# Attention mixed through an adjacency matrix, with residual and layer norm

A Trainium2 kernel in raw Bass, and a series of changes to it. Each change is traced through the code, then its result is given.

The kernel runs eight batches on hand-written instruction streams for the sync, tensor, scalar, vector and gpsimd engines, ordered only by semaphores. In the first two batches the tensor engine also forms adjacency times x in eight groups: each group of adj_raw is loaded into one of two slots, rounded by the scalar engine into adj_high, and the remainder is subtracted into adj_low, by the vector engine for group 0 and by gpsimd for groups 1 to 7. Scores go to two PSUM buffers, the vector engine takes maxima, and the scalar engine writes exponentials and their sums. Each batch's ax is divided by those sums into ax_scaled, aggregated with probs, mixed with the value weights, added to x and normalized. Batches 0 to 3 run in hardware loops, and the last batch has its own semaphores and a path split in halves.

## The reference

~~~python
import numpy as np
import jax
import jax.numpy as jnp
def _softmax(x, axis=-1):
    return jax.nn.softmax(x, axis=axis)
def _gelu(x):
    return jax.nn.gelu(x, approximate=True)
def _silu(x):
    return jax.nn.silu(x)
def _sigmoid(x):
    return jax.nn.sigmoid(x)
def _layernorm(x, axis=-1, eps=1e-05):
    m = jnp.mean(x, axis=axis, keepdims=True)
    v = jnp.var(x, axis=axis, keepdims=True)
    return (x - m) / jnp.sqrt(v + eps)
def _scatter_add(tgt, idx, src, axis=0):
    return tgt.at[idx].add(src)
def _segment_sum(src, seg, n):
    return jax.ops.segment_sum(src, seg, n)
kernel_name = 'mk_adj_resnorm_d1_adj_r2_9a4d7a'
def setup_inputs(seed: int=0):
    np.random.seed(seed)
    _w = jnp.asarray
    def _rec_inputs():
        import jax
        import jax.numpy as jnp
        _gk = jax.random.key(seed)
        x = -0.0005207 + 1.001 * jax.random.normal(jax.random.fold_in(_gk, 1), (8, 1024, 64), jnp.float32)
        _a = jax.random.bernoulli(jax.random.fold_in(_gk, 2), 0.0078125, (1024, 1024))
        _a = jnp.logical_or(_a, jnp.swapaxes(_a, -1, -2))
        _a = jnp.logical_or(_a, jnp.eye(1024, dtype=bool))
        _af = _a.astype(jnp.float32)
        _af = _af * jax.random.uniform(jax.random.fold_in(_gk, 3), (1024, 1024), jnp.float32, 0.05, 1)
        adj = _af
        return (x, adj)
    x, adj = _rec_inputs()
    def _L0_gnn_setup():
        import jax, jax.numpy as jnp
        import numpy as np
        B, N, C_IN, C_OUT = (16, 1024, 64, 64)
        key = jax.random.key(seed)
        ks = jax.random.split(key, 7)
        scale = 1.0 / np.sqrt(C_IN)
        return {'x': jax.random.normal(ks[0], (B, N, C_IN), dtype=jnp.float32), 'adj': jax.random.uniform(ks[1], (N, N), dtype=jnp.float32), 'Wq': jax.random.normal(ks[2], (C_OUT, C_IN), dtype=jnp.float32) * scale, 'bq': jax.random.normal(ks[3], (C_OUT,), dtype=jnp.float32) * scale, 'Wk': jax.random.normal(ks[4], (C_OUT, C_IN), dtype=jnp.float32) * scale, 'bk': jax.random.normal(ks[5], (C_OUT,), dtype=jnp.float32) * scale, 'Wv': jax.random.normal(ks[6], (C_OUT, C_IN), dtype=jnp.float32) * scale}
    _L0_gnn_all = _L0_gnn_setup()
    _L0_gnn_in = {k: v for k, v in _L0_gnn_all.items() if k in ('Wq', 'bq', 'Wk', 'bk', 'Wv')}
    del _L0_gnn_all
    return {'x': x, 'adj': adj, 'L0_gnn_Wq': _L0_gnn_in['Wq'], 'L0_gnn_bq': _L0_gnn_in['bq'], 'L0_gnn_Wk': _L0_gnn_in['Wk'], 'L0_gnn_bk': _L0_gnn_in['bk'], 'L0_gnn_Wv': _L0_gnn_in['Wv']}
def reference(x, adj, L0_gnn_Wq, L0_gnn_bq, L0_gnn_Wk, L0_gnn_bk, L0_gnn_Wv):
    import jax
    import jax.numpy as jnp
    def _L0_gnn_ref(x, adj, Wq, bq, Wk, bk, Wv):
        import jax, jax.numpy as jnp
        import numpy as np
        B, N, C_IN, C_OUT = (16, 1024, 64, 64)
        Q = jnp.einsum('bnc,oc->bno', x, Wq) + bq
        K = jnp.einsum('bnc,oc->bno', x, Wk) + bk
        V = jnp.einsum('bnc,oc->bno', x, Wv)
        score = jnp.einsum('bnc,bmc->bnm', Q, K)
        score = jax.nn.softmax(score, axis=1)
        score = jnp.einsum('bnm,mc->bnc', score, adj)
        out = jnp.einsum('bnm,bmc->bnc', score, V)
        return out
    x = _layernorm(x + _L0_gnn_ref(x, adj, L0_gnn_Wq, L0_gnn_bq, L0_gnn_Wk, L0_gnn_bk, L0_gnn_Wv), axis=-1)
    return x
_drawn_inputs = setup_inputs
def setup_inputs(seed=0):
    import zlib
    import numpy as np
    out = dict(_drawn_inputs(seed))
    spreads = {}
    factors = {}
    for name, (base, spread) in spreads.items():
        noise = np.random.default_rng([zlib.crc32(name.encode()), seed]).standard_normal(out[name].shape)
        drawn = base * np.exp(spread * noise) if base else spread * noise
        out[name] = jnp.asarray(drawn.astype(out[name].dtype))
    for name, factor in factors.items():
        out[name] = (out[name] * factor).astype(out[name].dtype)
    return out
~~~

## The kernel

This version passes the check below.

~~~python
from contextlib import ExitStack
import concourse.bass as bass
from concourse import mybir
F32 = mybir.dt.float32
F32R = mybir.dt.float32r
ALU = mybir.AluOpType
ACT = mybir.ActivationFunctionType
AX_X = mybir.AxisListType.X
B, N, C = 8, 1024, 64
P = 128
NCH = N // P
BANK = 512
HALVES = N // BANK
STEPS = NCH // 2
EPS = 1e-5
SCORE_BUFS = 2
Y_BANKS = 2
RAW_ADJ = 2
ADJ_BUFS = 2
HEAD = 2
LOOPED = B - HEAD - 2
LAST = B - 1
HALF_K = NCH // HALVES
def bits(ap):
    return ap.bitcast(F32)
def gnn_resnorm_kernel(nc: bass.Bass, xT, xn, adjT, w_all, out):
    ctx = ExitStack()
    with ctx:
        def sb(name, shape, dt=F32):
            return ctx.enter_context(nc.sbuf_tensor(name, shape, dt))
        def pb(name, shape):
            return ctx.enter_context(nc.psum_tensor(name, shape, F32))
        def sem(name):
            return ctx.enter_context(nc.semaphore(name))
        weights = sb("weights", [P, 2 * P + 1])
        w_raw = weights[:, 0:P]
        wv = weights[:, P:2 * P]
        bias = weights[:, 2 * P:2 * P + 1]
        w_high = sb("w_high", [P, P], F32R)
        w_low = sb("w_low", [P, P], F32R)
        x_raw = sb("x_raw", [P, N])
        x_split = sb("x_split", [P, N], F32R)
        q_high = sb("q_high", [P, 2, N], F32R)
        q_low = sb("q_low", [P, 2, N], F32R)
        k_split = sb("k_split", [P, 2, N], F32R)
        x_nodes = sb("x_nodes", [P, NCH, B * C])
        xn_high = sb("xn_high", [P, NCH, B * C], F32R)
        xn_low = sb("xn_low", [P, NCH, B * C], F32R)
        adj_raw = sb("adj_raw", [P, RAW_ADJ, NCH * P])
        adj_high = sb("adj_high", [P, ADJ_BUFS, NCH * P], F32R)
        adj_low = sb("adj_low", [P, ADJ_BUFS, NCH * P], F32R)
        ax = sb("ax", [P, NCH, B * C])
        ax_scaled = sb("ax_scaled", [P, 2, NCH, C])
        probs = sb("probs", [P, 2, NCH, N])
        neg_max = sb("neg_max", [P, 2, NCH])
        sums = sb("sums", [P, 2, NCH])
        recip = sb("recip", [P, 2, NCH])
        agg = sb("agg", [P, N])
        y = sb("y", [P, NCH, C])
        cent = sb("cent", [P, NCH, C])
        normed = sb("normed", [P, NCH, C])
        stats = sb("stats", [P, NCH, 6])
        moments = sb("moments", [P, NCH, 2])
        var_eps = sb("var_eps", [P, NCH])
        rstd = sb("rstd", [P, NCH])
        neg_half = sb("neg_half", [P, NCH])
        start_mark = sb("start_mark", [P, 16])
        scores = [pb(f"scores{i}", [P, N]) for i in range(SCORE_BUFS)]
        acc = pb("acc", [P, N])
        misc = pb("misc", [P, N])
        xn_split = [sem(f"xn_split{i}") for i in range(4)]
        first_adj_split = sem("first_adj_split")
        last_divided = sem("last_divided")
        last_aggregated = [sem(f"last_aggregated{i}") for i in range(HALVES)]
        last_copied = [sem(f"last_copied{i}") for i in range(HALVES)]
        last_mixed = [sem(f"last_mixed{i}") for i in range(HALVES)]
        last_added = [sem(f"last_added{i}") for i in range(HALVES)]
        last_stats = [sem(f"last_stats{i}") for i in range(HALVES)]
        last_moments = [sem(f"last_moments{i}") for i in range(HALVES)]
        last_var = [sem(f"last_var{i}") for i in range(HALVES)]
        last_deviation = [sem(f"last_deviation{i}") for i in range(HALVES)]
        last_rstd = [sem(f"last_rstd{i}") for i in range(HALVES)]
        last_centered = [sem(f"last_centered{i}") for i in range(HALVES)]
        last_normalized = [sem(f"last_normalized{i}") for i in range(HALVES)]
        w_landed = sem("w_landed")
        x_landed = sem("x_landed")
        xn_landed = [sem(f"xn_landed{i}") for i in range(4)]
        adj_landed = [sem(f"adj_landed{i}") for i in range(RAW_ADJ)]
        q_doubled = [sem(f"q_doubled{i}") for i in range(2)]
        out_stored = sem("out_stored")
        projected = sem("projected")
        scores_ready = sem("scores_ready")
        ax_ready = sem("ax_ready")
        aggregated = sem("aggregated")
        mixed = sem("mixed")
        w_rounded = sem("w_rounded")
        x_rounded = sem("x_rounded")
        xn_rounded = [sem(f"xn_rounded{i}") for i in range(4)]
        adj_rounded = sem("adj_rounded")
        q_rounded = sem("q_rounded")
        k_rounded = sem("k_rounded")
        exp_done = sem("exp_done")
        agg_copied = sem("agg_copied")
        w_split = sem("w_split")
        q_split = sem("q_split")
        k_split_done = sem("k_split_done")
        max_done = sem("max_done")
        ax_copied = sem("ax_copied")
        recip_done = sem("recip_done")
        residual_added = sem("residual_added")
        stats_done = sem("stats_done")
        moments_done = sem("moments_done")
        var_done = sem("var_done")
        rstd_done = sem("rstd_done")
        constant_set = sem("constant_set")
        x_split_done = sem("x_split_done")
        adj_split = sem("adj_split")
        ax_divided = sem("ax_divided")
        centered = sem("centered")
        normalized = sem("normalized")
        XN_PARTS = len(xn_landed)
        XN_K = NCH // XN_PARTS
        FROM_ONE = (k_split_done, residual_added, agg_copied, scores_ready, mixed, centered,
                    aggregated, normalized, out_stored)
        def after(count):
            return count + 1
        def exp_count(batch, chunks):
            return batch * NCH + (chunks + SCORE_BUFS)
        def ax_count(group):
            return group + (1 + Y_BANKS)
        def half_k(h):
            return slice(h * HALF_K, (h + 1) * HALF_K)
        block = ctx.enter_context(nc.Block())
        @block.sync
        def _(sp):
            def load_x(batch):
                for half in range(2):
                    sp.dma_start(x_raw[half * C:(half + 1) * C, :], xT[batch]).then_inc(x_landed, 16)
            def load_adj(j):
                if j == RAW_ADJ:
                    sp.wait_ge(first_adj_split, 1)
                if j > RAW_ADJ:
                    sp.wait_ge(adj_split, j - RAW_ADJ)
                sp.dma_start(adj_raw[:, j % RAW_ADJ, :], adjT[j]).then_inc(adj_landed[j % RAW_ADJ], 16)
            load_x(0)
            load_adj(0)
            for part in range(XN_PARTS):
                ks = slice(part * XN_K, (part + 1) * XN_K)
                sp.dma_start(x_nodes[:, ks, :], xn[:, ks, :]).then_inc(xn_landed[part], 16)
            def double_q(batch, par):
                sp.wait_ge(q_rounded, batch * HALVES + HALVES)
                sp.dma_start(bits(q_high[C:P, par, :]), bits(q_high[0:C, par, :])).then_inc(q_doubled[par], 16)
                sp.wait_ge(q_split, batch * HALVES + HALVES)
                sp.dma_start(bits(q_low[C:P, par, :]), bits(q_low[0:C, par, :])).then_inc(q_doubled[par], 16)
            load_adj(1)
            double_q(0, 0)
            sp.wait_ge(x_split_done, 1)
            load_x(1)
            load_adj(2)
            sp.wait_ge(x_split_done, 2)
            load_x(2)
            double_q(1, 1)
            for j in range(3, 6):
                load_adj(j)
            sp.wait_ge(x_split_done, 3)
            load_x(3)
            load_adj(6)
            double_q(2, 0)
            load_adj(7)
            def store(b):
                sp.wait_ge(normalized, after(b + 1))
                sp.dma_start(out[b], normed[:, :, :]).then_inc(out_stored, 16)
            with sp.Fori(0, LOOPED // 2) as i:
                for par in range(2):
                    b = i * 2 + par
                    sp.wait_ge(x_split_done, b + HEAD + 2)
                    load_x(b + HEAD + 2)
                    double_q(b + HEAD + 1, 1 - par)
                    store(b)
            for b in range(LOOPED, LAST):
                if b + HEAD + 1 < B:
                    double_q(b + HEAD + 1, 1 - b % 2)
                store(b)
            for h in range(HALVES):
                sp.wait_ge(last_normalized[h], 1)
                sp.dma_start(out[LAST][:, h * HALF_K * C:(h + 1) * HALF_K * C],
                             normed[:, half_k(h), :]).then_inc(out_stored, 16)
            sp.wait_ge(out_stored, after(16 * (LAST + HALVES)))
        @block.tensor
        def _(pe):
            def project(batch):
                pe.wait_ge(x_split_done, batch + 1)
                pe.wait_ge(k_split_done, after(batch * HALVES))
                for h in range(HALVES):
                    cols = slice(h * BANK, (h + 1) * BANK)
                    nc.tensor.matmul(misc[:, cols], w_high[:, :], x_split[:, cols],
                                     start=True, stop=False)
                    nc.tensor.matmul(misc[:, cols], w_low[:, :], x_split[:, cols],
                                     start=False, stop=True).then_inc(projected, 1)
            def score(batch, par, u):
                if u == 0:
                    pe.wait_ge(q_doubled[par], (batch - par) * 16 + 32)
                    pe.wait_ge(k_split_done, after(batch * HALVES + HALVES))
                for s in range(2):
                    j = 2 * u + s
                    pe.wait_ge(exp_done, exp_count(batch, j + 1 - SCORE_BUFS))
                    for h in range(HALVES):
                        cols = slice(h * BANK, (h + 1) * BANK)
                        keys = k_split[:, par, j * P:(j + 1) * P]
                        nc.tensor.matmul(scores[s][:, cols], keys, q_high[:, par, cols],
                                         start=True, stop=False)
                        last = nc.tensor.matmul(scores[s][:, cols], keys, q_low[:, par, cols],
                                                start=False, stop=True)
                    last.then_inc(scores_ready, 1)
            def adj_times_x(group, u):
                if group == 0:
                    pe.wait_ge(first_adj_split, 1)
                else:
                    pe.wait_ge(adj_split, group)
                pe.wait_ge(ax_copied, group + 1)
                rows = acc[:, (u % Y_BANKS) * BANK:(u % Y_BANKS + 1) * BANK]
                a, b = adj_high[:, u % ADJ_BUFS, :], adj_low[:, u % ADJ_BUFS, :]
                for k in range(NCH):
                    if group == 0 and k % XN_K == 0:
                        pe.wait_ge(xn_split[k // XN_K], 1)
                    ms = slice(k * P, (k + 1) * P)
                    nc.tensor.matmul(rows, a[:, ms], xn_high[:, k, :], start=(k == 0), stop=False)
                    nc.tensor.matmul(rows, a[:, ms], xn_low[:, k, :], start=False, stop=False)
                    last = nc.tensor.matmul(rows, b[:, ms], xn_high[:, k, :], start=False,
                                            stop=(k == NCH - 1))
                last.then_inc(ax_ready, 1)
            def aggregate(b, par, u, into):
                if u == 0:
                    if into is acc:
                        pe.wait_ge(ax_divided, b + 1)
                    else:
                        pe.wait_ge(last_divided, 1)
                    pe.wait_ge(exp_done, exp_count(b, NCH))
                    if into is acc:
                        pe.wait_ge(agg_copied, after(b))
                for h in range(HALVES):
                    for s in range(2):
                        last = nc.tensor.matmul(
                            into[s * C:(s + 1) * C, h * BANK:(h + 1) * BANK],
                            ax_scaled[:, par, 2 * u + s, :],
                            probs[:, par, 2 * u + s, h * BANK:(h + 1) * BANK],
                            start=(u == 0), stop=(u == STEPS - 1))
                    if into is not acc and u == STEPS - 1:
                        last.then_inc(last_aggregated[h], 1)
                if into is acc:
                    last.then_inc(aggregated, 1)
            def mix(ks, done):
                for k in ks:
                    last = nc.tensor.matmul(misc[:, k * P:(k + 1) * P], agg[:, k * P:(k + 1) * P],
                                            wv, start=True, stop=True)
                last.then_inc(done, 1)
            pe.wait_ge(w_split, 1)
            project(0)
            for b in range(HEAD):
                for u in range(STEPS):
                    adj_times_x(b * STEPS + u, u)
                    if u == 0:
                        project(b + 1)
                    score(b, b, u)
            pe.wait_ge(ax_copied, ax_count(NCH - 1))
            def batch(b, par, scoring, projecting):
                for u in range(STEPS):
                    aggregate(b, par, u, acc)
                    if projecting and u == 0:
                        pe.wait_ge(residual_added, after(b))
                        project(b + HEAD + 1)
                    if scoring:
                        score(b + HEAD, par, u)
                if projecting:
                    pe.wait_ge(k_split_done, after((b + HEAD + 2) * HALVES))
                else:
                    pe.wait_ge(residual_added, after(b))
                pe.wait_ge(agg_copied, after(b + 1))
                mix(range(NCH), mixed)
            with pe.Fori(0, LOOPED // 2) as i:
                for par in range(2):
                    batch(i * 2 + par, par, True, True)
            for b in range(LOOPED, LAST - 1):
                batch(b, b % 2, b + HEAD < B, b + HEAD + 1 < B)
            for u in range(STEPS):
                aggregate(LAST - 1, (LAST - 1) % 2, u, acc)
            for u in range(STEPS):
                aggregate(LAST, LAST % 2, u, scores[0])
                if u == 1:
                    pe.wait_ge(residual_added, after(LAST - 1))
                    pe.wait_ge(agg_copied, after(LAST))
                    mix(range(NCH), mixed)
            pe.wait_ge(residual_added, after(LAST))
            for h in range(HALVES):
                pe.wait_ge(last_copied[h], 1)
                mix(range(h * HALF_K, (h + 1) * HALF_K), last_mixed[h])
        @block.scalar
        def _(act):
            act.dma_start(weights[:, :], w_all).then_inc(w_landed, 16)
            def round_x(batch):
                act.wait_ge(x_landed, batch * 32 + 32)
                if not isinstance(batch, int) or batch > 0:
                    act.wait_ge(projected, batch * HALVES)
                nc.scalar.activation(x_split[:, :], x_raw[:, :], ACT.Copy).then_inc(x_rounded, 1)
            def round_q(batch, par):
                for h in range(HALVES):
                    cols = slice(h * BANK, (h + 1) * BANK)
                    act.wait_ge(projected, batch * HALVES + (h + 1))
                    if not isinstance(batch, int) or batch > 1:
                        act.wait_ge(scores_ready, after((batch - 1) * NCH))
                    nc.scalar.activation(q_high[0:C, par, cols], misc[0:C, cols], ACT.Identity,
                                         bias=bias[0:C, :]).then_inc(q_rounded, 1)
            def round_k(batch, par):
                for h in range(HALVES):
                    cols = slice(h * BANK, (h + 1) * BANK)
                    act.wait_ge(projected, batch * HALVES + (h + 1))
                    nc.scalar.activation(k_split[C:P, par, cols], misc[C:P, cols], ACT.Identity,
                                         bias=bias[C:P, :]).then_inc(k_rounded, 1)
            def round_xn(part):
                act.wait_ge(xn_landed[part], 16)
                ks = slice(part * XN_K, (part + 1) * XN_K)
                nc.scalar.activation(xn_high[:, ks, :], x_nodes[:, ks, :], ACT.Copy).then_inc(xn_rounded[part], 1)
            def round_adj(group):
                act.wait_ge(adj_landed[group % RAW_ADJ], 16 * (group // RAW_ADJ + 1))
                act.wait_ge(ax_copied, group + 1)
                nc.scalar.activation(adj_high[:, group % ADJ_BUFS, :], adj_raw[:, group % RAW_ADJ, :],
                                     ACT.Copy).then_inc(adj_rounded, 1)
            def exps(batch, par, u, aggregating=None):
                if aggregating is not None:
                    act.wait_ge(aggregated, after(aggregating * STEPS + (u + 1)))
                for s in range(2):
                    j = 2 * u + s
                    act.wait_ge(max_done, batch * NCH + (j + 1))
                    nc.scalar.activation(probs[:, par, j, :], scores[s][:, :], ACT.Exp,
                                         bias=neg_max[:, par, j:j + 1],
                                         accum_out=sums[:, par, j:j + 1]).then_inc(exp_done, 1)
            act.wait_ge(w_landed, 16)
            nc.scalar.activation(w_high[:, :], w_raw, ACT.Copy).then_inc(w_rounded, 1)
            round_x(0)
            round_adj(0)
            round_xn(0)
            round_q(0, 0)
            round_xn(2)
            round_xn(3)
            round_k(0, 0)
            round_adj(1)
            round_x(1)
            for b in range(HEAD):
                for u in range(STEPS):
                    if b * STEPS + u + 2 < NCH:
                        round_adj(b * STEPS + u + 2)
                    if u == 0:
                        round_q(b + 1, (b + 1) % 2)
                    if u == 1:
                        round_k(b + 1, (b + 1) % 2)
                    if u == 2:
                        round_x(b + 2)
                    exps(b, b, u)
            def batch(b, par, scoring, projecting, splitting):
                for u in range(STEPS):
                    if u == STEPS - 1:
                        act.wait_ge(aggregated, after(b * STEPS + STEPS))
                        act.wait_ge(mixed, after(b))
                        nc.scalar.activation(agg[:, :], acc[:, :], ACT.Copy).then_inc(agg_copied, 1)
                    if projecting and u == 0:
                        round_q(b + HEAD + 1, 1 - par)
                    if projecting and u == 1:
                        round_k(b + HEAD + 1, 1 - par)
                    if splitting and u == 3:
                        round_x(b + HEAD + 2)
                    if scoring:
                        exps(b + HEAD, par, u, b)
            with act.Fori(0, LOOPED // 2) as i:
                for par in range(2):
                    batch(i * 2 + par, par, True, True, True)
            for b in range(LOOPED, LAST):
                batch(b, b % 2, b + HEAD < B, b + HEAD + 1 < B, b + HEAD + 2 < B)
            act.wait_ge(last_aggregated[0], 1)
            act.wait_ge(mixed, after(LAST))
            nc.scalar.activation(agg[:, 0:BANK], scores[0][:, 0:BANK], ACT.Copy).then_inc(last_copied[0], 1)
            for h in range(HALVES):
                act.wait_ge(last_var[h], 1)
                nc.scalar.activation(rstd[:, half_k(h)], var_eps[:, half_k(h)],
                                     ACT.Sqrt).then_inc(last_deviation[h], 1)
        @block.vector
        def _(dve):
            starts = [exp_done] * SCORE_BUFS + [ax_copied] * Y_BANKS + list(FROM_ONE)
            for n, semaphore in enumerate(starts):
                nc.vector.memset(start_mark[:, n:n + 1], 0.0).then_inc(semaphore, 1)
            def split_q(batch, par):
                for h in range(HALVES):
                    cols = slice(h * BANK, (h + 1) * BANK)
                    dve.wait_ge(q_rounded, batch * HALVES + (h + 1))
                    nc.vector.scalar_tensor_tensor(
                        out=q_low[0:C, par, cols], in0=misc[0:C, cols], scalar=bias[0:C, :],
                        in1=bits(q_high[0:C, par, cols]), op0=ALU.add, op1=ALU.subtract).then_inc(q_split, 1)
            def split_k(batch, par):
                for h in range(HALVES):
                    cols = slice(h * BANK, (h + 1) * BANK)
                    dve.wait_ge(k_rounded, batch * HALVES + (h + 1))
                    nc.vector.scalar_tensor_tensor(
                        out=k_split[0:C, par, cols], in0=misc[C:P, cols], scalar=bias[C:P, :],
                        in1=bits(k_split[C:P, par, cols]), op0=ALU.add, op1=ALU.subtract).then_inc(k_split_done, 1)
            def maxima(batch, par, u):
                for s in range(2):
                    j = 2 * u + s
                    dve.wait_ge(scores_ready, after(batch * NCH + (j + 1)))
                    nc.vector.tensor_reduce(neg_max[:, par, j:j + 1], scores[s][:, :], AX_X, ALU.max,
                                            negate=True).then_inc(max_done, 1)
            def reciprocals(batch, par):
                dve.wait_ge(exp_done, exp_count(batch, NCH))
                nc.vector.reciprocal(recip[:, par, :], sums[:, par, :]).then_inc(recip_done, 1)
            def residual_and_moments(b):
                dve.wait_ge(mixed, after(b + 1))
                dve.wait_ge(centered, after(b))
                nc.vector.tensor_tensor(y[:, :, :], misc[:, :].rearrange("p (k c) -> p k c", k=NCH)[:, :, 0:C],
                                        x_nodes[:, :, bass.ds(b * C, C)], ALU.add).then_inc(residual_added, 1)
                dve.wait_ge(residual_added, after(b + 1))
                for k in range(NCH):
                    last = nc.vector.bn_stats(stats[:, k, :], y[:, k, :])
                last.then_inc(stats_done, 1)
                dve.wait_ge(stats_done, b + 1)
                nc.vector.memset(start_mark[:, 0:1], 0.0)
                for k in range(NCH):
                    last = nc.vector.bn_aggr(moments[:, k, :], stats[:, k, :])
                last.then_inc(moments_done, 1)
                dve.wait_ge(moments_done, b + 1)
                dve.wait_ge(normalized, after(b))
                nc.vector.tensor_scalar(var_eps[:, :], moments[:, :, 1], EPS, None, ALU.add).then_inc(var_done, 1)
            def split_x(batch):
                dve.wait_ge(x_rounded, batch + 1)
                nc.vector.tensor_tensor(x_split[C:P, :], x_raw[C:P, :], bits(x_split[C:P, :]),
                                        ALU.subtract).then_inc(x_split_done, 1)
            def split_xn(part):
                ks = slice(part * XN_K, (part + 1) * XN_K)
                dve.wait_ge(xn_rounded[part], 1)
                nc.vector.tensor_tensor(xn_low[:, ks, :], x_nodes[:, ks, :], bits(xn_high[:, ks, :]),
                                        ALU.subtract).then_inc(xn_split[part], 1)
            dve.wait_ge(w_rounded, 1)
            nc.vector.tensor_tensor(w_low[:, :], w_raw, bits(w_high[:, :]), ALU.subtract).then_inc(w_split, 1)
            split_x(0)
            dve.wait_ge(adj_rounded, 1)
            nc.vector.tensor_tensor(adj_low[:, 0, :], adj_raw[:, 0, :], bits(adj_high[:, 0, :]),
                                    ALU.subtract).then_inc(first_adj_split, 1)
            dve.wait_ge(xn_landed[1], 16)
            ks = slice(XN_K, 2 * XN_K)
            nc.vector.tensor_copy(xn_high[:, ks, :], x_nodes[:, ks, :]).then_inc(xn_rounded[1], 1)
            split_xn(1)
            split_q(0, 0)
            split_xn(3)
            split_k(0, 0)
            split_x(1)
            for b in range(HEAD):
                for u in range(STEPS):
                    group = b * STEPS + u
                    dve.wait_ge(ax_ready, group + 1)
                    nc.vector.tensor_copy(ax[:, group, :],
                                          acc[:, (u % Y_BANKS) * BANK:(u % Y_BANKS + 1) * BANK]).then_inc(ax_copied, 1)
                    maxima(b, b, u)
                    if u == 0:
                        split_q(b + 1, (b + 1) % 2)
                    if u == 1:
                        split_k(b + 1, (b + 1) % 2)
                    if u == 2:
                        split_x(b + 2)
            reciprocals(0, 0)
            def batch(b, par, scoring, projecting, following):
                if following:
                    reciprocals(b + 1, 1 - par)
                if isinstance(b, int) and b + 1 == LAST:
                    dve.wait_ge(recip_done, LAST + 1)
                    dve.wait_ge(aggregated, after((LAST - 1) * STEPS))
                    nc.vector.tensor_tensor(ax_scaled[:, LAST % 2, :, :], ax[:, :, LAST * C:B * C],
                                            recip[:, LAST % 2, :].unsqueeze(2).broadcast_to([P, NCH, C]),
                                            ALU.mult).then_inc(last_divided, 1)
                for u in range(STEPS):
                    if scoring:
                        maxima(b + HEAD, par, u)
                    if projecting and u == 0:
                        split_q(b + HEAD + 1, 1 - par)
                    if projecting and u == 1:
                        split_k(b + HEAD + 1, 1 - par)
                residual_and_moments(b)
            with dve.Fori(0, LOOPED // 2) as i:
                for par in range(2):
                    batch(i * 2 + par, par, True, True, True)
            for b in range(LOOPED, LAST):
                batch(b, b % 2, b + HEAD < B, b + HEAD + 1 < B, b + 1 < B)
            dve.wait_ge(last_aggregated[1], 1)
            dve.wait_ge(mixed, after(LAST))
            nc.vector.tensor_copy(agg[:, BANK:N], scores[0][:, BANK:N]).then_inc(last_copied[1], 1)
            dve.wait_ge(centered, after(LAST))
            for h in range(HALVES):
                ks = half_k(h)
                dve.wait_ge(last_mixed[h], 1)
                nc.vector.tensor_tensor(y[:, ks, :], misc[:, :].rearrange("p (k c) -> p k c", k=NCH)[:, ks, 0:C],
                                        x_nodes[:, ks, LAST * C:B * C], ALU.add).then_inc(last_added[h], 1)
                dve.wait_ge(last_added[h], 1)
                for k in range(h * HALF_K, (h + 1) * HALF_K):
                    last = nc.vector.bn_stats(stats[:, k, :], y[:, k, :])
                last.then_inc(last_stats[h], 1)
                dve.wait_ge(last_stats[h], 1)
                for k in range(h * HALF_K, (h + 1) * HALF_K):
                    last = nc.vector.bn_aggr(moments[:, k, :], stats[:, k, :])
                last.then_inc(last_moments[h], 1)
                dve.wait_ge(last_moments[h], 1)
                dve.wait_ge(normalized, after(LAST))
                nc.vector.tensor_scalar(var_eps[:, ks], moments[:, ks, 1], EPS, None, ALU.add).then_inc(last_var[h], 1)
            dve.wait_ge(out_stored, after(16 * LAST))
            for h in range(HALVES):
                ks = half_k(h)
                dve.wait_ge(last_deviation[h], 1)
                nc.vector.reciprocal(recip[:, 0, ks], rstd[:, ks]).then_inc(last_rstd[h], 1)
                dve.wait_ge(last_rstd[h], 1)
                dve.wait_ge(last_centered[h], 1)
                nc.vector.tensor_tensor(normed[:, ks, :], cent[:, ks, :],
                                        recip[:, 0, ks].unsqueeze(2).broadcast_to([P, HALF_K, C]),
                                        ALU.mult).then_inc(last_normalized[h], 1)
        @block.gpsimd
        def _(pool):
            def split_x(batch):
                pool.wait_ge(x_rounded, batch + 1)
                nc.gpsimd.tensor_tensor(x_split[C:P, :], x_raw[C:P, :], bits(x_split[C:P, :]),
                                        ALU.subtract).then_inc(x_split_done, 1)
                pool.wait_ge(x_split_done, batch + 1)
            def divide_ax(b, par):
                pool.wait_ge(recip_done, b + 1)
                nc.gpsimd.tensor_tensor(ax_scaled[:, par, :, :], ax[:, :, bass.ds(b * C, C)],
                                        recip[:, par, :].unsqueeze(2).broadcast_to([P, NCH, C]),
                                        ALU.mult).then_inc(ax_divided, 1)
            def center(b):
                pool.wait_ge(moments_done, b + 1)
                pool.wait_ge(normalized, after(b))
                nc.gpsimd.tensor_tensor(cent[:, :, :], y[:, :, :],
                                        moments[:, :, 0:1].broadcast_to([P, NCH, C]),
                                        ALU.subtract).then_inc(centered, 1)
            def normalize(b):
                pool.wait_ge(var_done, b + 1)
                nc.gpsimd.tensor_tensor(rstd[:, :], var_eps[:, :], neg_half[:, :], ALU.pow).then_inc(rstd_done, 1)
                pool.wait_ge(rstd_done, b + 1)
                pool.wait_ge(centered, after(b + 1))
                pool.wait_ge(out_stored, after(b * 16))
                nc.gpsimd.tensor_tensor(normed[:, :, :], cent[:, :, :],
                                        rstd[:, :].unsqueeze(2).broadcast_to([P, NCH, C]),
                                        ALU.mult).then_inc(normalized, 1)
            nc.gpsimd.memset(neg_half[:, :], -0.5).then_inc(constant_set, 1)
            pool.wait_ge(constant_set, 1)
            for part in range(0, XN_PARTS, 2):
                pool.wait_ge(xn_rounded[part], 1)
                ks = slice(part * XN_K, (part + 1) * XN_K)
                nc.gpsimd.tensor_tensor(xn_low[:, ks, :], x_nodes[:, ks, :], bits(xn_high[:, ks, :]),
                                        ALU.subtract).then_inc(xn_split[part], 1)
            for j in range(1, NCH):
                pool.wait_ge(adj_rounded, j + 1)
                nc.gpsimd.tensor_tensor(adj_low[:, j % ADJ_BUFS, :], adj_raw[:, j % RAW_ADJ, :],
                                        bits(adj_high[:, j % ADJ_BUFS, :]), ALU.subtract).then_inc(adj_split, 1)
            pool.wait_ge(ax_copied, ax_count(NCH - 1))
            divide_ax(0, 0)
            def batch(b, par, splitting, following):
                if following:
                    pool.wait_ge(aggregated, after(b * STEPS))
                    divide_ax(b + 1, 1 - par)
                if splitting:
                    pool.wait_ge(ax_divided, b + 2)
                    split_x(b + HEAD + 2)
                center(b)
                normalize(b)
            with pool.Fori(0, LOOPED // 2) as i:
                for par in range(2):
                    batch(i * 2 + par, par, True, True)
            for b in range(LOOPED, LAST):
                batch(b, b % 2, b + HEAD + 2 < B, b + 1 < LAST)
            for h in range(HALVES):
                ks = half_k(h)
                pool.wait_ge(last_moments[h], 1)
                pool.wait_ge(normalized, after(LAST))
                nc.gpsimd.tensor_tensor(cent[:, ks, :], y[:, ks, :],
                                        moments[:, ks, 0:1].broadcast_to([P, HALF_K, C]),
                                        ALU.subtract).then_inc(last_centered[h], 1)
def kernel(x, adj, L0_gnn_Wq, L0_gnn_bq, L0_gnn_Wk, L0_gnn_bk, L0_gnn_Wv):
    import numpy as np
    import concourse.bacc as bacc
    from concourse.bass_utils import run_bass_kernel_spmd
    def laid(a):
        return np.ascontiguousarray(a)
    x, adj = np.asarray(x), np.asarray(adj)
    arrays = {
        "xT": laid(x.transpose(0, 2, 1)),
        "xn": laid(x.reshape(B, NCH, P, C).transpose(2, 1, 0, 3).reshape(P, NCH, B * C)),
        "adjT": laid(adj.reshape(NCH, P, NCH, P).transpose(0, 3, 2, 1).reshape(NCH, P, NCH * P)),
        "w_all": laid(np.hstack([
            np.tile(np.hstack([np.asarray(L0_gnn_Wq).T, np.asarray(L0_gnn_Wk).T]), (2, 1)),
            np.tile(np.asarray(L0_gnn_Wv).T, (2, 2)),
            np.hstack([np.asarray(L0_gnn_bq), np.asarray(L0_gnn_bk)]).reshape(P, 1)])),
    }
    nc = bacc.Bacc("TRN2", target_bir_lowering=False, num_devices=1)
    args = [nc.dram_tensor(name, a.shape, mybir.dt.from_np(a.dtype), kind="ExternalInput").ap()
            for name, a in arrays.items()]
    out = nc.dram_tensor("out", (B, P, NCH * C), F32, kind="ExternalOutput").ap()
    gnn_resnorm_kernel(nc, *args, out)
    r = run_bass_kernel_spmd(nc, [arrays], core_ids=[0])
    got = r.results[0]["out"]
    return laid(got.reshape(B, P, NCH, C).transpose(0, 2, 1, 3).reshape(B, N, C))
~~~

## The check

Each version is built for the chip and then run in the instruction-level simulator with its race detector on. The run must end, and the outputs must be finite and agree with the reference within bounds. A version can fail by a data race (a PSUM bank conflict among them), a semaphore race, a deadlock, NaN or inf, wrong values, a read of memory that it has not written, or a refusal by the build. The simulator fills memory that was never written with NaN and refuses most reads of bytes that still belong to an earlier tile.

## Change 1, to the kernel above

~~~diff
--- before.py
+++ after.py
@@ -69,8 +69,6 @@
         acc = pb("acc", [P, N])
         misc = pb("misc", [P, N])
         xn_split = [sem(f"xn_split{i}") for i in range(4)]
-        first_adj_split = sem("first_adj_split")
-        last_divided = sem("last_divided")
         last_aggregated = [sem(f"last_aggregated{i}") for i in range(HALVES)]
         last_copied = [sem(f"last_copied{i}") for i in range(HALVES)]
         last_mixed = [sem(f"last_mixed{i}") for i in range(HALVES)]
@@ -137,10 +135,8 @@
                 for half in range(2):
                     sp.dma_start(x_raw[half * C:(half + 1) * C, :], xT[batch]).then_inc(x_landed, 16)
             def load_adj(j):
-                if j == RAW_ADJ:
-                    sp.wait_ge(first_adj_split, 1)
-                if j > RAW_ADJ:
-                    sp.wait_ge(adj_split, j - RAW_ADJ)
+                if j >= RAW_ADJ:
+                    sp.wait_ge(adj_split, j - RAW_ADJ + 1)
                 sp.dma_start(adj_raw[:, j % RAW_ADJ, :], adjT[j]).then_inc(adj_landed[j % RAW_ADJ], 16)
             load_x(0)
             load_adj(0)
@@ -213,10 +209,7 @@
                                                 start=False, stop=True)
                     last.then_inc(scores_ready, 1)
             def adj_times_x(group, u):
-                if group == 0:
-                    pe.wait_ge(first_adj_split, 1)
-                else:
-                    pe.wait_ge(adj_split, group)
+                pe.wait_ge(adj_split, group + 1)
                 pe.wait_ge(ax_copied, group + 1)
                 rows = acc[:, (u % Y_BANKS) * BANK:(u % Y_BANKS + 1) * BANK]
                 a, b = adj_high[:, u % ADJ_BUFS, :], adj_low[:, u % ADJ_BUFS, :]
@@ -231,10 +224,7 @@
                 last.then_inc(ax_ready, 1)
             def aggregate(b, par, u, into):
                 if u == 0:
-                    if into is acc:
-                        pe.wait_ge(ax_divided, b + 1)
-                    else:
-                        pe.wait_ge(last_divided, 1)
+                    pe.wait_ge(ax_divided, b + 1)
                     pe.wait_ge(exp_done, exp_count(b, NCH))
                     if into is acc:
                         pe.wait_ge(agg_copied, after(b))
@@ -441,7 +431,7 @@
             split_x(0)
             dve.wait_ge(adj_rounded, 1)
             nc.vector.tensor_tensor(adj_low[:, 0, :], adj_raw[:, 0, :], bits(adj_high[:, 0, :]),
-                                    ALU.subtract).then_inc(first_adj_split, 1)
+                                    ALU.subtract).then_inc(adj_split, 1)
             dve.wait_ge(xn_landed[1], 16)
             ks = slice(XN_K, 2 * XN_K)
             nc.vector.tensor_copy(xn_high[:, ks, :], x_nodes[:, ks, :]).then_inc(xn_rounded[1], 1)
@@ -472,7 +462,7 @@
                     dve.wait_ge(aggregated, after((LAST - 1) * STEPS))
                     nc.vector.tensor_tensor(ax_scaled[:, LAST % 2, :, :], ax[:, :, LAST * C:B * C],
                                             recip[:, LAST % 2, :].unsqueeze(2).broadcast_to([P, NCH, C]),
-                                            ALU.mult).then_inc(last_divided, 1)
+                                            ALU.mult).then_inc(ax_divided, 1)
                 for u in range(STEPS):
                     if scoring:
                         maxima(b + HEAD, par, u)
~~~

The change drops first_adj_split and last_divided, so the vector engine's split of group 0 and its last divide increment adj_split and ax_divided, which the gpsimd engine also increments. Two things are to be checked: whether adj_split reaching 1 always means that group 0's adj_low is written, and whether the vector engine's increment of ax_divided is ordered after every gpsimd increment of it.

The vector engine splits group 0 behind `dve.wait_ge(adj_rounded, 1)`; gpsimd splits groups 1 to 7, starting behind a wait for adj_rounded at 2. That second count comes from round_adj(1), which needs adj_landed[1], two counts of ax_copied supplied by the opening memsets, and, through round_k(0, 0) ahead of it, `projected` at 2. `projected` rests on split_x(0), which stands directly ahead of the group 0 split in the vector stream. No wait therefore puts gpsimd's first increment of adj_split after the vector engine's. For group 0, `pe.wait_ge(adj_split, group + 1)` asks for 1, and either increment meets it. If gpsimd's comes first, the tensor engine goes on with adj_low[:, 0, :] unwritten: a semaphore race.

On ax_divided, gpsimd counts batches 0 to 6. The vector divide for batch 7 waits for recip_done at 8 and aggregated at 25, which cover aggregates only through batch 5. Nothing places it after gpsimd's divide for batch 6, so aggregate(6)'s wait for 7 is open to both. That second fault lies batches later; the adj_split wait belongs to the first group and is met first.

Verdict: it fails with a semaphore race.

Result: the version failed with a semaphore race.

~~~text
SemaphoreRace: Pool (I-1744) increments semaphore 166:adj_split from 1 to 2 and is not ordered after PE (I-180)'s wait for it >= 1, which can be met by DVE (I-1294) (incremented it to 1) and also by this update: on hardware the wait may pass after either.
~~~

## Change 2, to the kernel above

~~~diff
--- before.py
+++ after.py
@@ -152,6 +152,7 @@
                 sp.dma_start(bits(q_high[C:P, par, :]), bits(q_high[0:C, par, :])).then_inc(q_doubled[par], 16)
                 sp.wait_ge(q_split, batch * HALVES + HALVES)
                 sp.dma_start(bits(q_low[C:P, par, :]), bits(q_low[0:C, par, :])).then_inc(q_doubled[par], 16)
+            load_adj(0)
             load_adj(1)
             double_q(0, 0)
             sp.wait_ge(x_split_done, 1)
@@ -213,10 +214,7 @@
                                                 start=False, stop=True)
                     last.then_inc(scores_ready, 1)
             def adj_times_x(group, u):
-                if group == 0:
-                    pe.wait_ge(first_adj_split, 1)
-                else:
-                    pe.wait_ge(adj_split, group)
+                pe.wait_ge(adj_split, group + 1)
                 pe.wait_ge(ax_copied, group + 1)
                 rows = acc[:, (u % Y_BANKS) * BANK:(u % Y_BANKS + 1) * BANK]
                 a, b = adj_high[:, u % ADJ_BUFS, :], adj_low[:, u % ADJ_BUFS, :]
@@ -231,10 +229,7 @@
                 last.then_inc(ax_ready, 1)
             def aggregate(b, par, u, into):
                 if u == 0:
-                    if into is acc:
-                        pe.wait_ge(ax_divided, b + 1)
-                    else:
-                        pe.wait_ge(last_divided, 1)
+                    pe.wait_ge(ax_divided, b + 1)
                     pe.wait_ge(exp_done, exp_count(b, NCH))
                     if into is acc:
                         pe.wait_ge(agg_copied, after(b))
~~~

The change issues load_adj(0) a second time and has adj_times_x and aggregate wait on adj_split and ax_divided in every case, in place of first_adj_split and last_divided, at one more than the group or batch index. Two things are to be checked: whether adj_split and ax_divided reach the counts awaited for the last group and batch, and whether the repeated load keeps adj_raw and adj_landed[0] consistent with their readers.

Gpsimd increments adj_split for j from 1 to 7, seven times, while adj_times_x now asks for 8 at group 7. divide_ax runs for batches 0 to 6, also seven times, while aggregate asks for ax_divided at 8 in batch 7. Neither count is reached. Group 0's wait for 1 is also met by the split of group 1, not of group 0. These faults lie on the tensor engine, behind loads that must land first.

The sync engine issues load_x(0), load_adj(0), four xn loads and then load_adj(0) again, with no wait among them. Both adjacency loads write adj_raw[:, 0, :]. The Trainium skill's page "DMA: Bandwidth & Descriptors" says two DMAs on one engine and queue are not ordered in their writes without a semaphore wait, so the second write races with the first. It is met first.

The bytes are equal, but the counts are not harmless. Both loads add to adj_landed[0], so 16 can mix completions of two unfinished loads, and round_adj(2)'s wait for 32 can pass before load_adj(2) lands.

Verdict: it fails with a data race.

Result: the version failed with a data race.

~~~text
RaceCondition: Single-core race (core 0)
WRITE(adj_raw) without proper synchronization with prior op WRITE(adj_raw) that updates adj_landed0 to 16, but this WRITE only waited on adj_landed0 >= 0. Both are SDMA packets (numbered per (queue, engine) ring, over the whole run, in the order their producers registered them): prior is packets on HWDGE queue of SP (qSPDynamicHW) engines 0,1,2,3,4,5,6,7,8,9,10,11,12,13,14,15 (#2 on engine 0); current is packets on HWDGE queue of SP (qSPDynamicHW) engines 0,1,2,3,4,5,6,7,8,9,10,11,12,13,14,15 (#7 on engine 0): same ring (engine 0), but no packet from #2 up to (not including) #7 carries DMB or  [cut]
[cut]
~~~

## Change 3, to the kernel above

~~~diff
--- before.py
+++ after.py
@@ -137,10 +137,8 @@
                 for half in range(2):
                     sp.dma_start(x_raw[half * C:(half + 1) * C, :], xT[batch]).then_inc(x_landed, 16)
             def load_adj(j):
-                if j == RAW_ADJ:
-                    sp.wait_ge(first_adj_split, 1)
-                if j > RAW_ADJ:
-                    sp.wait_ge(adj_split, j - RAW_ADJ)
+                if j >= RAW_ADJ:
+                    sp.wait_ge(adj_split, j - RAW_ADJ + 1)
                 sp.dma_start(adj_raw[:, j % RAW_ADJ, :], adjT[j]).then_inc(adj_landed[j % RAW_ADJ], 16)
             load_x(0)
             load_adj(0)
~~~

The change replaces load_adj's wait on first_adj_split with one on adj_split and raises the adj_split threshold of later loads by one. Two things are to be checked: whether load_adj(2) is still ordered after the vector engine's read of group 0 in adj_raw, and whether each raised threshold is reached without needing a load that the sync engine issues later.

load_adj(2) overwrites slot 0 of adj_raw. Its adj_split wait for 1 is met by gpsimd's split of group 1, which says nothing about the vector engine's read of group 0. Ahead of it on the sync engine, however, stands double_q(0, 0), with `sp.wait_ge(q_split, batch * HALVES + HALVES)`, a wait for 2. Both increments come from split_q(0, 0), which follows the group 0 subtract in the vector stream. The Trainium skill's page "PSUM — Partial Sum Buffer" calls VectorE's queue strict FIFO, so that read is over when the load issues. The scalar engine's read precedes it through adj_rounded.

For j from 3 to 7, load_adj(j) overwrites group j - 2, and a count of j - 1 means that gpsimd has split groups 1 to j - 1, one more than the slot needs. The split of group j - 1 needs load_adj(j - 1), issued earlier, and round_adj(j - 1), whose wait for ax_copied at j counts two memsets and the copies of groups 0 to j - 3. None of these needs load j or a load issued after it. The highest threshold is 6, and gpsimd makes seven increments.

Verdict: it passes the check.

Result: the version passed the check.
